# A change to a kernel

A Trainium2 kernel in raw Bass. Each change is traced through the code before it is run; then its result is given, and at the end why.

## The inputs

The reference program's inputs, by name, type and shape:

~~~text
L0_attn_hidden_states: float32 [2, 1024, 256]
L0_attn_W_attn: float32 [256, 768]
L0_attn_b_attn: float32 [768]
L0_attn_W_proj: float32 [256, 256]
L0_attn_b_proj: float32 [256]
L0_ffn_router_w: float32 [8, 256]
L0_ffn_wg: float32 [8, 256, 176]
L0_ffn_wu: float32 [8, 256, 176]
L0_ffn_wd: float32 [8, 176, 256]
L0_ffn_sg: float32 [256, 352]
L0_ffn_su: float32 [256, 352]
L0_ffn_sd: float32 [352, 256]
L1_attn_x_r: float32 [1, 1, 256]
L1_attn_x_w: float32 [1, 1, 256]
L1_attn_x_k: float32 [1, 1, 256]
L1_attn_x_v: float32 [1, 1, 256]
L1_attn_x_a: float32 [1, 1, 256]
L1_attn_x_g: float32 [1, 1, 256]
L1_attn_w0: float32 [1, 1, 256]
L1_attn_w1: float32 [256, 64]
L1_attn_w2: float32 [64, 256]
L1_attn_a0: float32 [1, 1, 256]
L1_attn_a1: float32 [256, 64]
L1_attn_a2: float32 [64, 256]
L1_attn_v0: float32 [1, 1, 256]
L1_attn_v1: float32 [256, 32]
L1_attn_v2: float32 [32, 256]
L1_attn_g1: float32 [256, 128]
L1_attn_g2: float32 [128, 256]
L1_attn_k_k: float32 [1, 1, 256]
L1_attn_k_a: float32 [1, 1, 256]
L1_attn_r_k: float32 [4, 64]
L1_attn_W_r: float32 [256, 256]
L1_attn_W_k: float32 [256, 256]
L1_attn_W_v: float32 [256, 256]
L1_attn_W_o: float32 [256, 256]
L1_attn_gn_scale: float32 [4, 64]
L1_attn_gn_offset: float32 [4, 64]
L1_ffn_Wg: float32 [2, 256]
L1_ffn_W0a: float32 [512, 256]
L1_ffn_b0a: float32 [512]
L1_ffn_W0b: float32 [256, 512]
L1_ffn_b0b: float32 [256]
L1_ffn_W1a: float32 [512, 256]
L1_ffn_b1a: float32 [512]
L1_ffn_W1b: float32 [256, 512]
L1_ffn_b1b: float32 [256]
~~~

## The kernel

This version passes the check below. Parts that the changes do not touch are left out, as marked.

~~~python
from contextlib import ExitStack
import numpy as np
import concourse.bass as bass
from concourse import mybir
ALU = mybir.AluOpType
ACT = mybir.ActivationFunctionType
AX = mybir.AxisListType
F32 = mybir.dt.float32
BF16 = mybir.dt.bfloat16
ds = bass.ds
P = 128
B, S, E = 2, 1024, 256
TILES = B * S // P
TPB = S // P
EH = E // P
# ... lines 16 to 18 left out
GPB = HEADS // GROUP
SLOPE = 2.0 ** (-8.0 / HEADS)
NEG = -1e30
# ... lines 22 to 36 left out
    def wait(self, mark=None):
# ... lines 38 to 44 left out
def layernorm_stats(nc, tag, x, stats, mean, rstd, eps, taken=True):
    with ExitStack() as ctx:
        sb = lambda n, s, d=F32: ctx.enter_context(nc.sbuf_tensor(tag + n, s, d))
        sem = lambda n: ctx.enter_context(nc.semaphore(tag + n))
        half, diff, var, std = (sb(n, [P, TILES]) for n in ("half", "diff", "var", "std"))
        chain_s, var_ready, std_ready = sem("chain"), sem("var_ready"), sem("std_ready")
        with nc.Block() as block:
            @block.vector
            def _(dve):
# ... lines 54 to 65 left out
                dve.scalar_tensor_tensor(var[:, :], var[:, :], 1.0 / E, diff[:, :], ALU.mult,
                                         ALU.add).then_inc(var_ready, 1)
# ... lines 68 to 77 left out
BUFS = 3
# ... lines 79 to 82 left out
UNIT_FEATURES = 2 * HD
STACK_DMAS = 2 * PRODUCTS + 1
def load_stack(sp, u, qt, kt, qparts, kparts, qrows16, stack_loaded):
    b, at, buf = u // GPB, (u % GPB) * UNIT_FEATURES, u % BUFS
    for r in range(PRODUCTS):
        sp.dma_start(qt[buf][r::PLACES, :, :], qparts[at:at + UNIT_FEATURES, :, QPART[r], b, :]
                     ).then_inc(stack_loaded[buf], 16)
        sp.dma_start(kt[buf][r::PLACES, :, :], kparts[at:at + UNIT_FEATURES, :, KPART[r], b, :]
                     ).then_inc(stack_loaded[buf], 16)
    sp.dma_start(qt[buf][EDGE::PLACES, :, :], qrows16[:, :, :]).then_inc(stack_loaded[buf], 16)
def project_qkv(nc, x, x_loaded, ident_loaded, w_loaded, edge_loaded, stats, mean, rstd, eps, ident, w, b_turned, b_v,
                krows, qflags, qrows16, qparts, kparts, v, qt, kt, stack_loaded):
    with ExitStack() as ctx:
        sb = lambda n, s, d=F32: ctx.enter_context(nc.sbuf_tensor("qkv_" + n, s, d))
        ps = lambda n, s, d=F32: ctx.enter_context(nc.psum_tensor("qkv_" + n, s, d))
        sem = lambda n: ctx.enter_context(nc.semaphore("qkv_" + n))
        half, diff, var, std = (sb(n, [P, TILES]) for n in ("half", "diff", "var", "std"))
# ... lines 100 to 113 left out
        with nc.Block() as block:
            @block.vector
            def _(dve):
                c = Chain(dve, chain_s)
                dve.memset(eps[:, :], EPS)
                for buf in range(BUFS):
                    dve.memset(qt[buf][:, :, :], 0.0).then_inc(cleared, 1)
# ... lines 121 to 124 left out
                def moments(n):
# ... lines 126 to 132 left out
                    dve.scalar_tensor_tensor(var[:, t], var[:, t], 1.0 / E, diff[:, t], ALU.mult,
                                             ALU.add).then_inc(var_ready, 1)
# ... lines 135 to 143 left out
                def evict(n):
                    for i, side in enumerate(SIDES):
# ... lines 146 to 148 left out
                        dve.scalar_tensor_tensor(rest[i][:, :], p_qk[i][:, :], b_turned[:, i:i + 1], part(side, 0, n),
                                                 ALU.add, ALU.subtract).then_inc(rest_ready, 1)
                    for j in range(2):
                        dve.wait_ge(v_ready, 2 * n + j + 1)
                        t = 4 * (n % CPS) + 2 * j
                        dve.tensor_tensor(v[:, 0, (n // CPS) * GPB:(n // CPS + 1) * GPB, t:t + 2, :].rearrange("p g t c -> p t g c"),
                                          p_v[j][:, :].rearrange("p (t g c) -> p t g c", t=2, g=GPB),
                                          b_v[:, :].rearrange("p (g c) -> p g c", g=GPB).unsqueeze(1).to_broadcast(
                                              [P, 2, GPB, GROUP * HD]), ALU.add).then_inc(v_used, 1)
# ... lines 158 to 165 left out
                dve.tensor_scalar(w[:, :, 0:E], w[:, :, 0:E], HD ** -0.5, None, ALU.mult).then_inc(scaled, 1)
# ... lines 167 to 178 left out
            def _(act):
# ... lines 180 to 183 left out
                def take(n):
                    for h in range(EH):
# ... lines 186 to 188 left out
                        act.copy(xt[n % 2][:, h, :], p_turn[h][:, :]).then_inc(xt_ready, 1)
                def mid(n, i):
                    act.wait_ge(rest_ready, 4 * n + i + 1)
                    act.copy(part(SIDES[i], 1, n), rest[i][:, :]).then_inc(mid_ready, 1)
# ... lines 193 to 214 left out
            def _(pool):
                for buf in range(BUFS):
                    pool.memset(kt[buf][:, :, :], 0.0).then_inc(cleared, 1)
# ... lines 218 to 228 left out
            def _(pe):
# ... lines 230 to 247 left out
                def values(n):
                    for j in range(2):
                        if n:
                            pe.wait_ge(v_used, 2 * (n - 1) + j + 1)
                        for t in range(2):
                            for h in range(EH):
                                mm = pe.matmul(p_v[j][:, t * E:(t + 1) * E], xt[n % 2][:, h, (2 * j + t) * P:(2 * j + t + 1) * P],
                                               w[:, h, 2 * E:3 * E], start=h == 0 and t == 0, stop=h == EH - 1,
                                               skip_group_check=True)
# ... lines 257 to 272 left out
            def _(sp):
                sp.wait_ge(cleared, 2 * BUFS)
                sp.wait_ge(edge_ready, 2)
                for buf in range(BUFS):
                    sp.dma_start(kt[buf][EDGE::PLACES, :, :], krows16[:, :, :]).then_inc(edge_done, 16)
# ... lines 278 to 353 left out
        after = [n for n, e in enumerate(part) if e[0] in ("scores", "pv", "out")]
# ... lines 355 to 380 left out
def attention_phase(nc, ident, ident16, causal16, anticausal16, abias, shift0, qparts, kparts, v, qrows16, qt, kt,
                    stack_loaded, attn):
    with ExitStack() as ctx:
        sb = lambda n, s, d=F32: ctx.enter_context(nc.sbuf_tensor("at_" + n, s, d))
        ps = lambda n, s, d=F32: ctx.enter_context(nc.psum_tensor("at_" + n, s, d))
        sem = lambda n: ctx.enter_context(nc.semaphore("at_" + n))
# ... lines 387 to 426 left out
        def wait_bank(pe, ev, n, u, third):
            bank = ring_bank(ev[n], third)
# ... lines 429 to 438 left out
        def tensor_slot(pe, u, third, turn, kind):
            ev, now = slot_events(kind), third
            for n, e in enumerate(ev):
                if in_ring(e):
                    wait_bank(pe, ev, n, u, third)
                    bank = p_ring[ring_bank(e, third)]
# ... lines 445 to 506 left out
        def scalar_slot(act, u, third, turn, kind):
            ev = slot_events(kind)
            for n, e in enumerate(ev):
# ... lines 510 to 524 left out
                elif e[0] == "take":
                    act.wait_ge(s["pv_done"], (u - e[2]) * NS + (NS if e[1] else LAST0 + 1))
                    act.copy(ot[:, :], p_out[:, :]).then_inc(s["out_taken"], 1)
        def vector_slot(dve, u, third, turn, kind):
            ev = slot_events(kind)
            for n, e in enumerate(ev):
                if e[0] == "fill":
                    _, pair, f = e[1:]
                    (_, where, first), h = FILLS[f // 2], 2 * pair + f % 2
                    bank = p_ring[ring_bank(e, third)]
# ... lines 535 to 544 left out
                    dve.tensor_reduce(dst, src, AX.X, ALU.max).then_inc(s["fill_used"], 1)
                elif e[0] == "max":
                    pair = e[1]
                    dve.wait_ge(s["fill_used"], ring_place(ev, n - 1, u))
                    dve.tensor_reduce(row_max[:, 2 * pair:2 * pair + 2, :].rearrange("p h (j e) -> p h e j", e=2),
                                      block_max[:, 2 * pair:2 * pair + 2, :].rearrange(
                                          "p h (e j c) -> p h e j c", e=2, j=TPB // 2),
                                      AX.X, ALU.max).then_inc(s["max_ready"], 1)
                elif e[0] == "out":
                    bank = p_ring[ring_bank(e, third)]
# ... lines 555 to 625 left out
def project_attention(nc, attn, x, bias, ident, w, stats):
    with ExitStack() as ctx:
        sb = lambda n, s, d=F32: ctx.enter_context(nc.sbuf_tensor("pa_" + n, s, d))
        ps = lambda n, s, d=F32: ctx.enter_context(nc.psum_tensor("pa_" + n, s, d))
        sem = lambda n: ctx.enter_context(nc.semaphore("pa_" + n))
# ... lines 631 to 638 left out
        with nc.Block() as block:
            @block.gpsimd
            def _(pool):
                pool.sem_inc(turn_psum, B)
                pool.sem_inc(proj_used, B)
                with pool.Fori(0, TPB) as t:
                    for b in range(B):
# ... lines 646 to 649 left out
                        pool.tensor_tensor(x_tile(t, b), x_tile(t, b), bias[:, :], ALU.add).then_inc(biased, 1)
# ... lines 651 to 683 left out
def normalise_and_turn(nc, tag, x, mean, rstd, ident, xt):
    with ExitStack() as ctx:
        sb = lambda n, s, d=F32: ctx.enter_context(nc.sbuf_tensor(tag + n, s, d))
        ps = lambda n, s, d=F32: ctx.enter_context(nc.psum_tensor(tag + n, s, d))
        sem = lambda n: ctx.enter_context(nc.semaphore(tag + n))
# ... lines 689 to 691 left out
        with nc.Block() as block:
# ... lines 693 to 715 left out
            def _(act):
                with act.Fori(0, TILES // 8) as r:
                    for j in range(4):
                        act.wait_ge(turned, r * 4 + j + 5)
                        first = 1 + 2 * (j % 2) * P
                        act.copy(xt[:, :, ds(r * 2 + j // 2, 1), first:first + 2 * P].rearrange("p h r c -> p (h r) c"),
                                 p_turn[j][:, :].rearrange("p (h c) -> p h c", h=EH)).then_inc(taken, 1)
EXPERTS, TOPK, HIDDEN, SHARED_HIDDEN = 8, 2, 176, 352
# ... lines 724 to 728 left out
def router_phase(nc, xt, wr, ident, ident16, priority, gates_t):
    with ExitStack() as ctx:
        sb = lambda n, s, d=F32: ctx.enter_context(nc.sbuf_tensor("ro_" + n, s, d))
        ps = lambda n, s, d=F32: ctx.enter_context(nc.psum_tensor("ro_" + n, s, d))
        sem = lambda n: ctx.enter_context(nc.semaphore("ro_" + n))
# ... lines 734 to 745 left out
        with nc.Block() as block:
# ... lines 747 to 764 left out
            def _(act):
                act.wait_ge(logits_ready, 1)
                act.copy(logits_t[:, :, :], p_logits[0:EXPERTS, :, :]).then_inc(logits_in, 1)
# ... lines 768 to 772 left out
            def _(dve):
                c = Chain(dve, chain_s)
                w = {n: t[:, :, :] for n, t in work.items()}
                tok = p_tok[:, 0:TILES * EXPERTS].rearrange("p (t e) -> p t e", e=EXPERTS)
# ... lines 777 to 787 left out
                dve.tensor_tensor(w["shifted"], tok, rows("top"), ALU.subtract).then_inc(shifted_ready, 1)
# ... lines 789 to 806 left out
def moe_phase(nc, x, xt, gates_t, select, w_gate, w_up, w_down, stats):
    with ExitStack() as ctx:
        sb = lambda n, s, d=F32: ctx.enter_context(nc.sbuf_tensor("moe_" + n, s, d))
        ps = lambda n, s, d=F32: ctx.enter_context(nc.psum_tensor("moe_" + n, s, d))
        sem = lambda n: ctx.enter_context(nc.semaphore("moe_" + n))
# ... lines 812 to 820 left out
        with nc.Block() as block:
# ... lines 822 to 859 left out
            def _(dve):
                dve.sem_inc(down_used, 1)
                with dve.Fori(0, NB) as n:
# ... lines 863 to 876 left out
                    dve.tensor_tensor(tiles, p_down[:, :, :], tiles, ALU.add).then_inc(down_used, 1)
# ... lines 878 to 880 left out
RH, RN = 4, 64
L = 64
# ... lines 883 to 887 left out
def time_mix_phase(nc, xt, vec, weights, head_spread, head_columns, head_ones, chunk_carry, out):
    with ExitStack() as ctx:
        sb = lambda n, s, d=F32: ctx.enter_context(nc.sbuf_tensor("tm_" + n, s, d))
        ps = lambda n, s, d=F32: ctx.enter_context(nc.psum_tensor("tm_" + n, s, d))
        sem = lambda n: ctx.enter_context(nc.semaphore("tm_" + n))
# ... lines 893 to 920 left out
        with nc.Block() as block:
            @block.vector
            def _(dve):
# ... lines 924 to 932 left out
                def step(front, back):
                    m, n = front, back
                    def mix(i):
# ... lines 936 to 938 left out
                        for h in range(EH):
                            ins = dve.scalar_tensor_tensor(
# ... lines 941 to 978 left out
                    if n is not None:
                        c.wait()
                        for h in range(EH):
                            ins = dve.scalar_tensor_tensor(coef[:, h, :], half_of("rt", h, n), v_("r_k", h),
# ... lines 983 to 1027 left out
            def tensor_step(pe, m, n):
                def first(i):
# ... lines 1030 to 1088 left out
            def scalar_step(act, m, n):
# ... lines 1090 to 1094 left out
                def take(i, dst, bias=None):
# ... lines 1096 to 1099 left out
                    if bias is None:
                        act.copy(blk(dst, m), p_full[i % 2][:, :, :]).then_inc(s["full_used"], 1)
# ... lines 1102 to 1105 left out
                if n is not None:
# ... lines 1107 to 1109 left out
                    for h in range(EH):
                        ins = act.activation(down[:, h, :, 1:], cum[:, h, :].rearrange("p (c l) -> p c l", l=L),
# ... lines 1112 to 1114 left out
                if m is not None:
                    low(0, low_w, ACT.Tanh)
                    low(1, low_a, None)
                    take(0, "bonus", "w0")
# ... lines 1119 to 1124 left out
                    take(2, "gt")
                    take(3, "rt")
                    take(4, "vt")
                    take(5, "kt")
            @block.scalar
            def _(act):
                rounds(scalar_step)(act)
LEVELS = [1 << i for i in range(L.bit_length() - 1)]
HALF_CHUNKS = P // L
def marks_of(*names):
    return {n: i + 1 for i, n in enumerate(names)} | {"each": len(names)}
INNER = [m for m in LEVELS if m > 1]
PE_MARKS = marks_of("turn", "a1", "a2", "a3", "w0", *[f"{k}{m}" for m in INNER for k in ("z", "xz", "zy")
# ... lines 1138 to 1146 stand in the diff
    with ExitStack() as ctx:
        sb = lambda n, s, d=F32: [ctx.enter_context(nc.sbuf_tensor(f"rc_{n}{b}", s, d)) for b in range(B)]
        sem = lambda n: [ctx.enter_context(nc.semaphore(f"rc_{n}{b}")) for b in range(B)]
        bank = [ctx.enter_context(nc.psum_tensor(f"rc_bank{b}", [P, 4, 512], F32)) for b in range(B)]
        bt, kt, vt = sb("bt", [P, EH, P]), sb("kt", [P, EH, P]), sb("vt", [P, EH, P])
        ar = sb("ar", [P, EH, 2 * P])
        tok_b, tok_k, tok_v = sb("tok_b", [P, E]), sb("tok_k", [P, E]), sb("tok_v", [P, E])
        aw = sb("aw", [P, RH, 2 * RN])
        ab = sb("ab", [P, 2, EH, 2, L])
        ak = sb("ak", [P, 2, EH, 2, L])
        X, Y, Z = sb("X", [P, RH, L]), sb("Y", [P, RH, L]), sb("Z", [P, RH, L])
        ta = sb("ta", [P, EH, 2, P])
        rh, y_own = sb("rh", [P, EH, P]), sb("y_own", [P, EH, P])
        gh = [sb(f"gh{c}_", [P, EH, 2, RN]) for c in range(2)]
        state = [sb(f"state{c}_", [P, EH, RN]) for c in range(2)]
        made, dve_did, act_did, staged = sem("made"), sem("dve_did"), sem("act_did"), sem("staged")
        y1_made = sem("y1_made")
# ... lines 1164 to 1168 left out
        def pe_wait(pe, t, b, dve=None, act=None):
            if dve:
                pe.wait_ge(dve_did[b], t * DVE_MARKS["each"] + DVE_MARKS[dve])
            if act:
                pe.wait_ge(act_did[b], t * ACT_MARKS["each"] + ACT_MARKS[act])
# ... lines 1174 to 1177 left out
        def decay_at(t, b, c):
            return ds(t * HALF_CHUNKS + (b * S // L + c), 1)
        def rounds(stages, carried):
            def program(eng):
                def run(t, skip, only):
                    for stage in stages:
                        if not (skip and stage in carried) and not (only and stage not in carried):
                            for b in range(B):
                                stage(t, b)
                run(0, True, False)
                for t in range(1, TPB):
                    run(t, False, False)
                run(TPB, False, True)
            return program
        def heads():
            return [(h, h // 2, h % 2) for h in range(RH)]
        def head_rows(par):
# ... lines 1195 to 1200 stand in the diff
            @block.tensor
            def _(pe):
                def turn(t, b):
                    pe.wait_ge(staged[b], t + 1)
                    if t:
                        pe.wait_ge(dve_did[b], t * DVE_MARKS["each"])
                        pe.wait_ge(act_did[b], t * ACT_MARKS["each"])
                    for n, (a, c) in enumerate(((bt, kt), (ar, vt))):
                        for h in range(EH):
                            pe.transpose(bank[b][:, n, h * P:(h + 1) * P], a[b][:, h, 0:P], ident[:, :])
                            mm = pe.transpose(bank[b][:, n, (2 + h) * P:(3 + h) * P], c[b][:, h, :], ident[:, :])
                    mm.then_inc(made[b], 1)
                def against_own(rows_of, banks, width, rhs):
                    def stage(t, b):
                        for half in range(EH):
                            for par, c in ((0, 0), (1, 1), (1, 0), (0, 1)):
                                r, cols = head_rows(par), chunk_rows(c)
                                mm = pe.matmul(bank[b][cols, banks[par], half * width:(half + 1) * width],
                                               rows_of[b][r, half, cols], rhs(b, r, half, cols),
                                               start=True, stop=True, skip_group_check=True)
                        mm.then_inc(made[b], 1)
                    return stage
                def both(b, r, half, cols):
                    return ar[b][r, half, :].rearrange("p (k c) -> p k c", k=2)[:, :, cols]
                def a1(t, b):
                    against_own(bt, (2, 3), 2 * L, both)(t, b)
                def a2(t, b):
                    pe_wait(pe, t, b, act="tok")
                    against_own(kt, (0, 1), 2 * L, both)(t, b)
# ... lines 1230 to 1271 stand in the diff
                        for par, c in ((0, 0), (1, 1), (1, 0), (0, 1)):
                            r, own = chunk_rows(c), head_rows(par)
                            mm = pe.matmul(bank[b][own, c, half * L:(half + 1) * L], ta[b][r, half, 0, own],
                                           ab[b][r, par, half, 1, :], start=True, stop=True, skip_group_check=True)
                    mm.then_inc(made[b], 1)
                def yv(t, b):
                    for half in range(EH):
                        for part in range(2):
                            for par, c in ((0, 0), (1, 1), (1, 0), (0, 1)):
                                r, own, h = chunk_rows(c), head_rows(par), 2 * half + par
                                lhs, rhs = ((ta[b][r, half, 1, own], ab[b][r, par, half, 1, :]),
                                            (tok_v[b][r, h * RN:(h + 1) * RN], ak[b][r, par, half, 1, :]))[part]
                                mm = pe.matmul(bank[b][own, 2 + c, half * L:(half + 1) * L], lhs, rhs,
                                               start=part == 0, stop=part == 1, skip_group_check=True)
                    mm.then_inc(made[b], 1)
                def gh_(c):
                    def stage(t, b):
                        if c == 0:
                            pe_wait(pe, t, b, dve="r")
                        r = chunk_rows(c)
                        for half in range(EH):
                            at = half * 2 * RN
                            for step in range(3):
                                for par in range(2):
                                    own, h = head_rows(par), 2 * half + par
                                    cols = slice(h * RN, (h + 1) * RN)
                                    lhs, rhs = ((ta[b][r, half, 0, own], tok_b[b][r, cols]),
                                                (tok_b[b][r, cols], ta[b][r, half, 1, own]),
                                                (tok_k[b][r, cols], tok_v[b][r, cols]))[step]
                                    col = at + (RN if step else 0)
                                    mm = pe.matmul(bank[b][own, c, col:col + RN], lhs, rhs, start=step < 2, stop=step != 1,
                                                   skip_group_check=True)
                        mm.then_inc(made[b], 1)
                    return stage
                def ys(c):
                    def stage(t, b):
                        if c == 0:
                            if last(t):
                                pe.wait_ge(dve_did[b], t * DVE_MARKS["each"])
                            else:
                                pe_wait(pe, t, b, act="w0")
                            pe.wait_ge(hop_done[b], (t - 1) * HOP_DONE["each"] + 1)
                        else:
                            hop_wait(pe, hop_done, HOP_DONE, t, b, "s0")
                        for half in range(EH):
                            for par in range(2):
                                own = head_rows(par)
                                mm = pe.matmul(bank[b][own, 0, half * P + c * L:half * P + (c + 1) * L],
                                               state[c][b][own, half, :], rh[b][own, half, c * L:(c + 1) * L],
                                               start=True, stop=True, skip_group_check=True)
                        mm.then_inc(hop_made[b], 1)
                    return stage
                def hop(c):
                    def stage(t, b):
                        for half in range(EH):
                            for par in range(2):
                                own = head_rows(par)
                                mm = pe.matmul(bank[b][own, 0, EH * P + half * RN:EH * P + (half + 1) * RN],
                                               gh[c][b][own, half, 0, :], state[c][b][own, half, :],
                                               start=True, stop=True, skip_group_check=True)
                        mm.then_inc(hop_made[b], 1)
                    return stage
# ... lines 1334 to 1340 stand in the diff
            @block.vector
            def _(dve):
                def did(b, ins):
                    ins.then_inc(dve_did[b], 1)
                def own(t, b, name):
                    dve.wait_ge(dve_did[b], t * DVE_MARKS["each"] + DVE_MARKS[name])
                def need(t, b, name):
                    dve.wait_ge(made[b], t * PE_MARKS["each"] + PE_MARKS[name])
                def masked(stage_name, dst, banks):
                    def stage(t, b):
                        need(t, b, stage_name)
                        did(b, dve.tensor_tensor(
                            dst[b][:, :, :, :, :].rearrange("p q h k l -> p q h (k l)"),
                            bank[b][:, banks, 0:EH * 2 * L].rearrange("p q (h c) -> p q h c", h=EH),
                            masks[:, :].unsqueeze(1).unsqueeze(1).to_broadcast([P, 2, EH, 2 * L]), ALU.mult))
                    return stage
                def x1(t, b):
                    need(t, b, "a3")
                    did(b, dve.tensor_tensor(
                        X[b][:, :, :].rearrange("p (h q) c -> p q h c", q=2),
                        bank[b][:, 2:4, 0:EH * L].rearrange("p q (h c) -> p q h c", h=EH),
# ... lines 1362 to 1379 stand in the diff
                    did(b, dve.tensor_tensor(
                        rh[b][:, :, :].rearrange("p h (c l) -> p h c l", l=L),
                        bank[b][:, 0:2, 0:EH * L].rearrange("p c (h l) -> p h c l", h=EH),
                        src("rt", t, b).rearrange("p h (c l) -> p h c l", l=L), ALU.add))
                def gh_(c):
                    def stage(t, b):
                        need(t, b, f"gh{c}")
                        made_here = bank[b][:, c, 0:EH * 2 * RN].rearrange("p (h k c) -> p h k c", h=EH, k=2)
                        did(b, dve.tensor_tensor(gh[c][b][:, :, 0, :], made_here[:, :, 0, :],
                                                 eye[:, :].unsqueeze(1).to_broadcast([P, EH, RN]), ALU.add))
                        did(b, dve.tensor_tensor(gh[c][b][:, :, 1, :], made_here[:, :, 1, :],
                                                 flat(data["chunk_decay"])[:, :, decay_at(t, b, c)].to_broadcast([P, EH, RN]),
                                                 ALU.mult))
                    return stage
                def advance(c):
                    def stage(t, b):
                        hop_wait(dve, hop_made, HOP_MADE, t, b, f"hop{c}")
                        for half in range(EH):
                            dve.scalar_tensor_tensor(
                                state[1 - c][b][:, half, :], bank[b][:, 0, EH * P + half * RN:EH * P + (half + 1) * RN],
                                flat(data["chunk_decay"])[:, half, decay_at(t - 1, b, c)], gh[c][b][:, half, 1, :],
                                ALU.mult, ALU.add).then_inc(hop_done[b], 1)
                        if c == 1:
                            dve.wait_ge(act_did[b], t * ACT_MARKS["each"])
                            dve.tensor_tensor(flat(yt)[:, :, ds((t - 1) * P + b * S, P)],
                                              bank[b][:, 0, 0:2 * P].rearrange("p (h c) -> p h c", h=EH),
                                              y_own[b][:, :, :], ALU.add).then_inc(y_out[b], 1)
                    return stage
# ... lines 1408 to 1417 stand in the diff
            @block.scalar
            def _(act):
                def need(t, b, name):
                    act.wait_ge(made[b], t * PE_MARKS["each"] + PE_MARKS[name])
                def tok(t, b):
# ... lines 1423 to 1440 stand in the diff
                    act.copy(y_own[b][:, :, :].rearrange("p h (c l) -> p h c l", l=L),
# ... lines 1442 to 1448 stand in the diff
            def _(pool):
                def stage(t, b):
                    pool.tensor_copy(ar[b][:, :, 0:P], src("at", t, b))
                    pool.tensor_copy(ar[b][:, :, P:2 * P], src("rt", t, b))
                    pool.tensor_copy(vt[b][:, :, :], src("vt", t, b))
                    pool.tensor_copy(kt[b][:, :, :], src("kt", t, b))
                    pool.tensor_copy(bt[b][:, :, :], src("bt", t, b)).then_inc(staged[b], 1)
                for b in range(B):
                    pool.memset(state[0][b][:, :, :], 0.0).then_inc(hop_done[b], 1)
                    stage(0, b)
                def y1(t, b):
# ... lines 1460 to 1470 stand in the diff
                for b in range(B):
                    y1(0, b)
                for t in range(TPB - 1):
                    for b in range(B):
                        pool.wait_ge(made[b], t * PE_MARKS["each"] + PE_MARKS["a3"])
                        stage(t + 1, b)
                    for b in range(B):
                        y1(t + 1, b)
def gate_and_project(nc, data, vec, w, x, stats):
    with ExitStack() as ctx:
        sb = lambda n, s, d=F32: ctx.enter_context(nc.sbuf_tensor("gp_" + n, s, d))
        ps = lambda n, s, d=F32: ctx.enter_context(nc.psum_tensor("gp_" + n, s, d))
        sem = lambda n: ctx.enter_context(nc.semaphore("gp_" + n))
        gated = [sb(f"gated{i}", [P, EH, TB]) for i in range(2)]
        p_proj = [ps(f"p_proj{i}", [P, TB // P, E]) for i in range(2)]
# ... lines 1486 to 1491 left out
        with nc.Block() as block:
            @block.vector
            def _(dve):
                dve.sem_inc(proj_ready, 2)
                with dve.Fori(0, NB // 2) as r:
                    for i in range(2):
                        n = r * 2 + i
                        dve.wait_ge(proj_ready, r * 2 + i + 1)
                        for h in range(EH):
                            dve.scalar_tensor_tensor(gated[i][:, h, :], rows("yt", h, n), v_("gn_scale", h),
                                                     rows("bonus", h, n), ALU.mult, ALU.add).then_inc(scaled_ready, 1)
                        for h in range(EH):
                            dve.wait_ge(scaled_ready, (r * 2 + i) * EH + h + 1)
                            dve.scalar_tensor_tensor(gated[i][:, h, :], gated[i][:, h, :], v_("gn_offset", h),
                                                     rows("gt", h, n), ALU.add, ALU.mult).then_inc(gated_ready, 1)
                    for i in range(2):
                        dve.wait_ge(proj_ready, r * 2 + i + 3)
                        tiles = x[:, ds((r * 2 + i) * (TB // P), TB // P), :]
                        dve.tensor_tensor(tiles, p_proj[i][:, :, :], tiles, ALU.add).then_inc(proj_used, 1)
# ... lines 1511 to 1528 left out
def switch_phase(nc, xt, w_switch, ident, masks):
    with ExitStack() as ctx:
        sb = lambda n, s, d=F32: ctx.enter_context(nc.sbuf_tensor("sw_" + n, s, d))
        ps = lambda n, s, d=F32: ctx.enter_context(nc.psum_tensor("sw_" + n, s, d))
        sem = lambda n: ctx.enter_context(nc.semaphore("sw_" + n))
        logits_t = sb("logits_t", [2, NB, TB])
        tok = sb("tok", [P, TILES, 2])
# ... lines 1536 to 1539 left out
        with nc.Block() as block:
# ... lines 1541 to 1553 left out
            def _(act):
                act.wait_ge(logits_ready, 1)
                act.copy(logits_t[:, :, :], p_logits[0:2, :, :]).then_inc(logits_in, 1)
# ... lines 1557 to 1564 left out
def switched_ffn_phase(nc, x, xt, masks, w_in, b_in, w_out, b_out, out):
    with ExitStack() as ctx:
        sb = lambda n, s, d=F32: ctx.enter_context(nc.sbuf_tensor("ff_" + n, s, d))
        ps = lambda n, s, d=F32: ctx.enter_context(nc.psum_tensor("ff_" + n, s, d))
        sem = lambda n: ctx.enter_context(nc.semaphore("ff_" + n))
# ... lines 1570 to 1576 left out
        with nc.Block() as block:
# ... lines 1578 to 1585 left out
            def _(pe):
                pe.sem_inc(out_used, 2)
                with pe.Fori(0, NB) as n:
                    def out(m):
# ... lines 1590 to 1593 left out
                        for t in range(TPN):
                            mm = pe.matmul(p_out[e][:, t, :], hidden[m % 2][:, t * P:(t + 1) * P], w_out[:, m, :],
                                           start=m % FT == 0 and t % 2 == 0, stop=m % FT == FT - 1,
                                           skip_group_check=True)
# ... lines 1598 to 1661 left out
def two_blocks_program(nc, d, out):
    with ExitStack() as ctx:
        def sb_in(scope):
            return lambda n, s, dt=F32: scope.enter_context(nc.sbuf_tensor(n, s, dt))
        sb, sem = sb_in(ctx), lambda n: ctx.enter_context(nc.semaphore(n))
# ... lines 1667 to 1669 left out
        ident, ident16 = sb("ident", [P, P]), sb("ident16", [P, P], BF16)
# ... lines 1671 to 1759 left out
        with ExitStack() as recurrence:
            sbr = sb_in(recurrence)
            chunk_masks, level_masks, level1_t, eye = (
# ... lines 1763 to 1780 left out
def shape_constants():
# ... lines 1782 to 1793 left out
    level1_t = (i // 2 == j // 2) & (j % 2 == 1) & (i % 2 == 0)
    hidden_slice = np.minimum(np.arange(WIDTH) // HIDDEN, EXPERTS)
    select = np.tile(hidden_slice[None] == np.arange(SLICES)[:, None], (3, 1))
    consts = dict(
        ident=np.eye(P), causal=np.where(col <= row, 0, NEG), anticausal=np.where(row <= col, 0, NEG),
# ... lines 1799 to 1844 left out
~~~

## The check

Each version is built for the chip and then run in the instruction-level simulator with its race detector on. The run must end, and the outputs must be finite and agree with the reference within bounds. A version can fail by a data race, a semaphore race, a deadlock, NaN or inf, wrong values, a read of memory that it has not written, or a refusal by the build. The simulator fills memory that was never written with NaN and refuses most reads of bytes that still belong to an earlier tile.

## Change 1, to the kernel above

~~~diff
--- before.py
+++ after.py
@@ -1138,9 +1138,9 @@
                                                       if not (k == "xz" and m == INNER[-1])],
                     "ta", "r", "yv", "gh0", "gh1")
 DVE_MARKS = marks_of("a1", "a2", "x1m", "x1",
-                     *[f"{k}{m}" for m in INNER for k in ("z", "x", "y") if not (k == "x" and m == INNER[-1])],
-                     "r", "g0", "d0", "g1", "d1")
-ACT_MARKS = marks_of("tok", "w0", "ta", "yp")
+                     *[f"{k}{m}" for m in INNER for k in ("z", "y")], "r", "g0", "d0", "g1", "d1")
+ACT_MARKS = marks_of("tok", "w0", *[f"x{m}" for m in INNER[:-1]], "ta", "yp")
+ZCOL = 3 * P
 HOP_MADE = marks_of("ys0", "hop0", "ys1", "hop1")
 HOP_DONE = marks_of("s0a", "s0", "s1a", "s1")
 def recurrence_phase(nc, data, ident, masks, level_masks, level1_t, eye, yt):
@@ -1195,6 +1195,10 @@
             return slice(par * RN, par * RN + RN)
         def chunk_rows(c):
             return slice(c * L, (c + 1) * L)
+        def crossed_rows(par, c):
+            return chunk_rows(c if par == 0 else 1 - c)
+        def four_tiles():
+            return [(2 * half + par, half, par, c) for half in range(EH) for par, c in ((0, 0), (0, 1), (1, 1), (1, 0))]
         def over_heads(mask):
             return mask.unsqueeze(1).to_broadcast([P, RH, mask.shape[-1]])
         with nc.Block() as block:
@@ -1230,42 +1234,61 @@
                 def a3(t, b):
                     pe_wait(pe, t, b, dve="a1")
                     against_own(ar, (2, 3), L, lambda b, r, half, cols: bt[b][r, half, cols])(t, b)
-                def per_head(n, lhs, rhs, width=L):
+                def w0(t, b):
+                    pe_wait(pe, t, b, dve="a2")
+                    for h, half, par, c in four_tiles():
+                        r = chunk_rows(c)
+                        mm = pe.matmul(bank[b][crossed_rows(par, c), par, half * RN:(half + 1) * RN], ak[b][r, par, half, 0, :],
+                                       tok_v[b][r, h * RN:(h + 1) * RN], start=True, stop=True, skip_group_check=True)
+                    mm.then_inc(made[b], 1)
+                def z(m):
                     def stage(t, b):
-                        for h, half, par in heads():
-                            for c in range(HALF_CHUNKS):
-                                r = chunk_rows(c)
-                                mm = pe.matmul(bank[b][r, n, h * width:(h + 1) * width], lhs(b, r, h, half, par),
-                                               rhs(b, r, h), start=True, stop=True, skip_group_check=True)
+                        if m == INNER[0]:
+                            pe_wait(pe, t, b, dve="x1")
+                        else:
+                            pe_wait(pe, t, b, act=f"x{m // 2}")
+                        for h, half, par, c in four_tiles():
+                            r = chunk_rows(c)
+                            mm = pe.matmul(bank[b][crossed_rows(par, c), par, ZCOL + half * L:ZCOL + (half + 1) * L],
+                                           ab[b][r, par, half, 0, :], X[b][r, h, :], start=True, stop=True, skip_group_check=True)
                         mm.then_inc(made[b], 1)
                     return stage
-                def w0(t, b):
-                    pe_wait(pe, t, b, dve="a2")
-                    per_head(0, lambda b, r, h, half, par: ak[b][r, par, half, 0, :],
-                             lambda b, r, h: tok_v[b][r, h * RN:(h + 1) * RN])(t, b)
-                def z(m):
-                    def stage(t, b):
-                        pe_wait(pe, t, b, dve="x1" if m == 2 else f"x{m // 2}")
-                        per_head(1, lambda b, r, h, half, par: ab[b][r, par, half, 0, :],
-                                 lambda b, r, h: X[b][r, h, :])(t, b)
-                    return stage
+                def x_sum(t, b):
+                    for par in range(2):
+                        for c in range(HALF_CHUNKS):
+                            r = chunk_rows(c)
+                            pe.matmul(bank[b][r, 2 + par, 0:EH * L], ident[r, r], X[b][r, par::2, :],
+                                      start=True, stop=True, skip_group_check=True)
                 def xz(m):
                     def stage(t, b):
                         if m == INNER[0]:
-                            pe.wait_ge(y1_made[b], 2 * t + 2)
+                            pe.wait_ge(y1_made[b], 4 * t + 4)
                         pe_wait(pe, t, b, dve=f"z{m}")
-                        per_head(2, lambda b, r, h, half, par: Y[b][r, h, :], lambda b, r, h: Z[b][r, h, :])(t, b)
+                        for h, half, par, c in four_tiles():
+                            r = crossed_rows(par, c)
+                            mm = pe.matmul(bank[b][chunk_rows(c), 2 + par, half * L:(half + 1) * L], Y[b][r, h, :], Z[b][r, h, :],
+                                           start=False, stop=True, skip_group_check=True)
+                        mm.then_inc(made[b], 1)
                     return stage
                 def zy(m):
                     def stage(t, b):
-                        pe_wait(pe, t, b, dve=f"z{m}")
-                        per_head(3, lambda b, r, h, half, par: Z[b][r, h, :], lambda b, r, h: Y[b][r, h, :])(t, b)
+                        pe_wait(pe, t, b, dve=f"z{m}", act="w0" if m == INNER[0] else None)
+                        for h in range(RH):
+                            for c in range(HALF_CHUNKS):
+                                r = chunk_rows(c)
+                                mm = pe.matmul(bank[b][r, 1, h * L:(h + 1) * L], Z[b][r, h, :], Y[b][r, h, :],
+                                               start=True, stop=True, skip_group_check=True)
+                        mm.then_inc(made[b], 1)
                     return stage
                 def ta_(t, b):
                     if t:
                         pe.wait_ge(y_out[b], t)
                     pe_wait(pe, t, b, dve=f"y{INNER[-1]}", act="w0")
-                    per_head(0, lambda b, r, h, half, par: Y[b][r, h, :], lambda b, r, h: aw[b][r, h, :], 2 * RN)(t, b)
+                    for h, half, par, c in four_tiles():
+                        r = crossed_rows(par, c)
+                        mm = pe.matmul(bank[b][chunk_rows(c), par, half * 2 * RN:(half + 1) * 2 * RN], Y[b][r, h, :], aw[b][r, h, :],
+                                       start=True, stop=True, skip_group_check=True)
+                    mm.then_inc(made[b], 1)
                 def r_(t, b):
                     pe_wait(pe, t, b, act="ta")
                     for half in range(EH):
@@ -1334,7 +1357,8 @@
                 ys0, hop0, ys1, hop1 = ys(0), hop(0), ys(1), hop(1)
                 stages = [turn, a1, a2, a3, w0]
                 for m in INNER:
-                    stages += [z(m), zy(m)] if m == INNER[-1] else [z(m), xz(m), zy(m)]
+                    stages += [z(m), x_sum] if m == INNER[0] else [z(m)]
+                    stages += [zy(m)] if m == INNER[-1] else [xz(m), zy(m)]
                     stages += {INNER[0]: [ys0, hop0], INNER[2]: [ys1, hop1]}.get(m, [])
                 stages += [ta_, r_, yv, gh_(0), gh_(1)]
                 rounds(stages, (ys0, hop0, ys1, hop1))(pe)
@@ -1362,18 +1386,19 @@
                         level_masks[:, 0, :].unsqueeze(1).unsqueeze(1).to_broadcast([P, 2, EH, L]), ALU.mult))
                     own(t, b, "x1m")
                     did(b, dve.tensor_tensor(X[b][:, :, :], X[b][:, :, :], over_heads(eye[:, :]), ALU.add))
-                def per_head(b, n):
-                    return bank[b][:, n, 0:RH * L].rearrange("p (h c) -> p h c", h=RH)
                 def z(m):
                     def stage(t, b):
                         need(t, b, f"z{m}")
-                        did(b, dve.tensor_tensor(Z[b][:, :, :], per_head(b, 1),
-                                                 over_heads(level_masks[:, LEVELS.index(m), :]), ALU.mult))
+                        did(b, dve.tensor_tensor(
+                            Z[b][:, :, :].rearrange("p (h q) c -> p q h c", q=2),
+                            bank[b][:, 0:2, ZCOL:ZCOL + EH * L].rearrange("p q (h c) -> p q h c", h=EH),
+                            level_masks[:, LEVELS.index(m), :].unsqueeze(1).unsqueeze(1).to_broadcast([P, 2, EH, L]), ALU.mult))
                     return stage
-                def grow(kind, buf, n, m):
+                def y(m):
                     def stage(t, b):
-                        need(t, b, {"x": "xz", "y": "zy"}[kind] + str(m))
-                        did(b, dve.tensor_tensor(buf[b][:, :, :], per_head(b, n), buf[b][:, :, :], ALU.add))
+                        need(t, b, f"zy{m}")
+                        did(b, dve.tensor_tensor(Y[b][:, :, :], bank[b][:, 1, 0:RH * L].rearrange("p (h c) -> p h c", h=RH),
+                                                 Y[b][:, :, :], ALU.add))
                     return stage
                 def r_(t, b):
                     need(t, b, "r")
@@ -1408,10 +1433,7 @@
                 adv0, adv1 = advance(0), advance(1)
                 stages = [masked("a1", ab, slice(2, 4)), masked("a2", ak, slice(0, 2)), x1]
                 for m in INNER:
-                    stages.append(z(m))
-                    if m != INNER[-1]:
-                        stages.append(grow("x", X, 2, m))
-                    stages.append(grow("y", Y, 3, m))
+                    stages += [z(m), y(m)]
                     stages += {INNER[0]: [adv0], INNER[2]: [adv1]}.get(m, [])
                 stages += [r_, gh_(0), gh_(1)]
                 rounds(stages, (adv0, adv1))(dve)
@@ -1423,18 +1445,27 @@
                     need(t, b, "turn")
                     act.copy(tok_b[b][:, :], bank[b][:, 0, 0:E])
                     act.copy(tok_k[b][:, :], bank[b][:, 0, E:2 * E])
-                    act.copy(aw[b][:, :, 0:RN], bank[b][:, 1, 0:E].rearrange("p (h c) -> p h c", h=RH))
+                    a_turned = bank[b][:, 1, 0:E].rearrange("p (h q c) -> p h q c", q=2, c=RN)
+                    act.copy(aw[b][:, 0::2, 0:RN], a_turned[:, :, 0, :])
+                    for c in range(HALF_CHUNKS):
+                        act.copy(aw[b][crossed_rows(1, c), 1::2, 0:RN], a_turned[chunk_rows(c), :, 1, :])
                     act.copy(tok_v[b][:, :], bank[b][:, 1, E:2 * E]).then_inc(act_did[b], 1)
                 def w0(t, b):
                     need(t, b, "w0")
-                    act.copy(aw[b][:, :, RN:2 * RN], bank[b][:, 0, 0:E].rearrange("p (h c) -> p h c", h=RH)
-                             ).then_inc(act_did[b], 1)
+                    act.copy(aw[b][:, :, RN:2 * RN].rearrange("p (h q) c -> p q h c", q=2),
+                             bank[b][:, 0:2, 0:EH * RN].rearrange("p q (h c) -> p q h c", h=EH)).then_inc(act_did[b], 1)
+                def x_(m):
+                    def stage(t, b):
+                        need(t, b, f"xz{m}")
+                        act.copy(X[b][:, :, :].rearrange("p (h q) c -> p q h c", q=2),
+                                 bank[b][:, 2:4, 0:EH * L].rearrange("p q (h c) -> p q h c", h=EH)).then_inc(act_did[b], 1)
+                    return stage
                 def ta_(t, b):
                     need(t, b, "ta")
                     for half in range(EH):
                         ins = act.copy(ta[b][:, half, :, :].rearrange("p k (q c) -> p q k c", q=2),
-                                       bank[b][:, 0, half * 2 * P:(half + 1) * 2 * P].rearrange(
-                                           "p (q k c) -> p q k c", q=2, k=2))
+                                       bank[b][:, 0:2, half * P:(half + 1) * P].rearrange(
+                                           "p q (k c) -> p q k c", k=2))
                     ins.then_inc(act_did[b], 1)
                 def y_(t, b):
                     need(t, b, "yv")
@@ -1442,7 +1473,7 @@
                              bank[b][:, 2:4, 0:EH * L].rearrange("p c (h l) -> p h c l", h=EH)
                              ).then_inc(act_did[b], 1)
                 for t in range(TPB):
-                    for stage in (tok, w0, ta_, y_):
+                    for stage in (tok, w0, *[x_(m) for m in INNER[:-1]], ta_, y_):
                         for b in range(B):
                             stage(t, b)
             @block.gpsimd
@@ -1460,11 +1491,14 @@
                     pool.wait_ge(dve_did[b], t * DVE_MARKS["each"] + DVE_MARKS["a1"])
                     if t:
                         pool.wait_ge(made[b], (t - 1) * PE_MARKS["each"] + PE_MARKS["ta"])
-                    pool.tensor_tensor(
-                        Y[b][:, :, :].rearrange("p (h q) c -> p q h c", q=2), ab[b][:, :, :, 0, :],
-                        level1_t[:, :].unsqueeze(1).unsqueeze(1).to_broadcast([P, 2, EH, L]), ALU.mult
-                        ).then_inc(y1_made[b], 1)
-                    pool.wait_ge(y1_made[b], 2 * t + 1)
+                    pool.tensor_tensor(Y[b][:, 0::2, :], ab[b][:, 0, :, 0, :],
+                                       level1_t[:, :].unsqueeze(1).to_broadcast([P, EH, L]), ALU.mult).then_inc(y1_made[b], 1)
+                    for c in range(HALF_CHUNKS):
+                        r = chunk_rows(c)
+                        pool.wait_ge(y1_made[b], 4 * t + 1 + c)
+                        pool.tensor_tensor(Y[b][crossed_rows(1, c), 1::2, :], ab[b][r, 1, :, 0, :],
+                                           level1_t[r, :].unsqueeze(1).to_broadcast([L, EH, L]), ALU.mult).then_inc(y1_made[b], 1)
+                    pool.wait_ge(y1_made[b], 4 * t + 3)
                     pool.tensor_tensor(Y[b][:, :, :], Y[b][:, :, :],
                                        over_heads(eye[:, :]), ALU.add
                                        ).then_inc(y1_made[b], 1)
~~~

### Trace

1. Hunks in order.
- Marks: DVE_MARKS loses the x marks (each = 19: a1 1, a2 2, x1m 3, x1 4, z2 5, y2 6, z4 7, y4 8, … z32 13, y32 14, r 15 … d1 19). ACT_MARKS gains x2..x16 (each = 8: tok 1, w0 2, x2 3, x4 4, x8 5, x16 6, ta 7, yp 8). ZCOL = 384. PE_MARKS is unchanged.
- Helpers crossed_rows, four_tiles.
- PE: w0 writes banks 0/1 cols 0:128; z writes banks 0/1 cols 384:512; new x_sum seeds banks 2/3 cols 0:128; xz accumulates there with start=False; zy moves to bank 1 cols 0:256; ta_ writes banks 0/1 cols 0:256; y1_made wait becomes 4t+4.
- PE stage list: x_sum after z2 only.
- DVE: z reads banks 0:2 at ZCOL; grow is replaced by y (bank 1); the X update is gone.
- ACT: tok splits the aw copy; w0 and ta_ read banks 0:2; new x_ copies banks 2:4 into X.
- Pool: y1 has four increments on y1_made, odd heads crossed.

2. Counts. PE increments made once each for z, xz, zy; x_sum has none and has no mark. DVE stages a1, a2, x1 (two), ten z/y, r, four gh: 19. ACT: tok, w0, four x_, ta_, y_: 8. Pool y1: 1 + 2 + 1 = 4 per t, so the values 4t+1, 4t+2, 4t+3, 4t+4 match the waits; t = 7 ends at 32. Each pool instruction waits on the one before, so every value has a single source. All four counters agree.

3. Deadlock? PE order per round: turn, a1, a2, a3, w0, z2, x_sum, xz2, zy2, ys0, hop0, z4, … z4 waits ACT x2, which needs made xz2, issued earlier. zy2 waits ACT w0, which needs made w0. xz2 waits y1_made 4t+4; pool y1(t) needs DVE a1(t) and made ta(t-1), both ahead of xz2 in PE order. Every wait points backwards in PE order.

4. Row tiles in one bank. The Trainium skill, "PSUM — Partial Sum Buffer", states that two TensorE writes from different row tiles of one tiling mode into one bank × quadrant collide. Each [P, 4, 512] fp32 slice n is one 2 KiB bank. w0 and z, order (par,c) = (0,0),(0,1),(1,1),(1,0): row tile c, output bank par, rows crossed. Bank 0 rows 0:64 ← tile 0, rows 64:128 ← tile 1; bank 1 rows 0:64 ← tile 1, rows 64:128 ← tile 0. The mapping repeats for half 1. xz and ta_: bank par (or 2+par), rows c, tile crossed; also one tile per bank × quadrant within the stage. Across stages, x_sum writes bank 3 rows 0:64 from tile 0 and xz2 writes it from tile 1. Between them stands `pe_wait(pe, t, b, dve=f"z{m}")`, which follows completion of z2, not of x_sum. For b = 1, x_sum's (par 1, c 0) matmul is followed by one more x_sum matmul and eight xz2(b=0) matmuls. No semaphore covers the pair, so it is a possible collision. Likewise z2 bank 1 rows 0:64 (tile 1) and zy2 (tile 0): zy2 waits DVE z2, which needs made z2, and that orders them.

5. Bank 1, zy(m) write against DVE z(m) read: `pe_wait(dve=f"z{m}")` orders it. zy2 against ACT w0's read of bank 1 cols 0:128: `act="w0"` orders it.

6. Banks 0/1, ACT w0 read against PE z2 write. ACT w0: `need(t, b, "w0")`, then reads `bank[b][:, 0:2, 0:EH * RN]`, all 128 partitions. PE z2 waits only `pe_wait(pe, t, b, dve="x1")`, then writes `bank[b][crossed_rows(par, c), par, ZCOL + …]`. DVE x1 needs made a3, which comes before w0; no wait on act w0 lies on that path. At t = 0, b = 0: made[0] reaches 5, ACT begins its copy, while PE runs w0(b=1) and then z2(b=0) once dve_did[0] ≥ 4. Is the column split 0:128 against 384:512 enough? The same PSUM page says a TensorE write and a ScalarE read in one bank × quadrant collide even at disjoint columns. In the passing code w0 used bank 0 and z bank 1. Now both share banks 0 and 1 with nothing ordering them. DVE z2's read of banks 0:2 (needs made 6) is unordered with ACT w0's read too, and that page counts read against read as a collision.

7. Bank 1, z(m) write against DVE y(m/2) read. DVE y2 reads `bank[b][:, 1, 0:RH * L]` after made zy2. PE z4 writes bank 1 cols 384:512 after `act=f"x{m // 2}"` only. ACT x2 needs made xz2, which precedes zy2. For t ≥ 1, ys0 waits hop_done (t-1)·4+1, met in the previous round, so it adds no order. y2 and z4 therefore overlap freely on bank 1; the same holds for z8, z16, z32. Formerly y read bank 3 and z wrote bank 1. For z8, ys1's hop_wait is in lines left out.

8. Bank 0, carried stages at t ≥ 1. hop0 writes cols 256:384 and DVE adv0 reads them after hop0; z4 then writes bank 0 cols 384:512 with no wait on hop_done. This is a third unordered bank pair.

9. Banks 2/3. x_sum overwrites cols 0:128, which DVE x1m read; z2's wait on x1 precedes it in PE order. xz4 writes after z4's wait on ACT x2, so ACT's read is finished. yv follows r_'s wait on ACT ta, which comes after x16 in ACT's queue. Accumulation: each x_sum matmul with start=True clears only its bank × two quadrants and sets bits on cols 0:128; xz adds in those columns, and nothing with start=True touches banks 2/3 until yv. PSUM holds X1 + YZ2 + …, the same sum grow formed.

10. SBUF orders. ACT x2 writes X, which z2 and x_sum read; it waits made xz2, a later matmul. The Trainium skill, "TensorE: Matmul & The Clock Gate", says matmuls end in program order, which covers both reads. xz(m) reads Y after DVE z(m), which sits behind y(m/2) on DVE; DVE y(m) writes Y after zy(m), which follows xz(m). tok writes aw[:, 1::2, 0:RN] on rows 64:128 then 0:64, and even heads on all rows, so ta_ reads written bytes.

11. Layout. Odd heads of Z, Y and aw are crossed; X is not. xz takes Y, Z at crossed rows to output rows c; zy keeps rows; ta_ uncrosses. level_masks and eye are applied over all 128 rows, right if both halves hold the same pattern; those lines are left out. ACT and Pool operands start at partitions 0 or 64 with input and output differing; Pool touches SBUF only, and its two inputs share r. Whether the builder accepts the shifted Pool output, the Trainium skill does not say.

12. Weighing. Counts, deadlock and values show no fault in the printed lines. A build refusal of the partition-shifted copies is possible but rests on unknown behaviour. The missing order in step 6 exists on every schedule, first at t = 0 between ACT w0 and PE z2 or DVE z2 on banks 0/1; steps 7, 8 and 4 follow later. The columns are disjoint, so a check by bytes alone might miss it, but a bank conflict counts as a race. The forecast is a PSUM bank race.

Verdict before the run: it fails with a data race (chance of passing: 27 in 100).

### Result

The version failed with a data race.

~~~text
PsumBankConflict: PSUM bank conflict (core 0): PE WRITE(rc_bank0) and the earlier Activation READ(rc_bank0) both use PSUM bank 0, partitions 0-31, and nothing orders them: the earlier instruction is Activation instruction #600 and engine PE is only synchronized with Activation instructions through #599.
Prior Instruction I-12177 : ACT TensorCopy wait:S[rc_made0]>=5 out=[dt.float32@rc_aw0_set+64:[[512, 128], [128, 2], [256, 2], [1, 64]]] in=[dt.float32@rc_bank0_set:[[2048, 128], [512, 2], [1, 128]]]  update:S[rc_act_did0]++1
Current Instruction I-7421 :  PE Matmult wait:S[rc_dve_did0]>=4 out=[dt.float32@rc_bank0_set+384:[[2048, 64], [1, 64]]] in=[dt.float32@rc_X0_set:[[256, 64], [1, 64]], dt.float32@rc_ab0_set:[[512, 64], [1, 64]]] start_tensor_calc=True stop_tensor_calc=True tile_size=(64, 64) tile_position=(0, 0) 
~~~

## Trying a fix

Step 6 found it: PE waits only `rc_dve_did0 >= 4`, while I-12177 still reads bank 0 for `w0`. The repair must order every new sharer: `w0` before `z2`, plus the pairs of steps 7, 8 and 4, including `adv1` before `z16`.

~~~diff
--- before.py
+++ after.py
@@ -1245,7 +1245,11 @@
                     def stage(t, b):
                         if m == INNER[0]:
-                            pe_wait(pe, t, b, dve="x1")
+                            pe_wait(pe, t, b, dve="x1", act="w0")
                         else:
-                            pe_wait(pe, t, b, act=f"x{m // 2}")
+                            pe_wait(pe, t, b, dve=f"y{m // 2}", act=f"x{m // 2}")
+                        if t and m == INNER[1]:
+                            pe.wait_ge(hop_done[b], (t - 1) * HOP_DONE["each"] + HOP_DONE["s0"] + 1)
+                        if t and m == INNER[3]:
+                            pe.wait_ge(y_out[b], t)
                         for h, half, par, c in four_tiles():
                             r = chunk_rows(c)
@@ -1255,4 +1259,5 @@
                     return stage
                 def x_sum(t, b):
+                    pe_wait(pe, t, b, dve="x1")
                     for par in range(2):
                         for c in range(HALF_CHUNKS):
@@ -1358,5 +1363,5 @@
                 stages = [turn, a1, a2, a3, w0]
                 for m in INNER:
-                    stages += [z(m), x_sum] if m == INNER[0] else [z(m)]
+                    stages += [x_sum, z(m)] if m == INNER[0] else [z(m)]
                     stages += [zy(m)] if m == INNER[-1] else [xz(m), zy(m)]
                     stages += {INNER[0]: [ys0, hop0], INNER[2]: [ys1, hop1]}.get(m, [])
~~~

Banks 0 and 1 gain an ordered handover before each `z`: ACT `w0`, DVE `y`, `adv0` by `hop_done` at 4(t-1)+3, `adv1` by `y_out` at t. With `x_sum` ahead of `z2`, the DVE `z2` mark that `xz2` awaits covers it. Every new wait names work whose PE inputs come earlier, so no cycle appears, and no count changes. The risks left are a hidden layout error in the crossed heads and left-out lines; they weigh little. Chance of passing: 85 in 100.

The patched version passed the check.

The run confirms that the waits order every pair the check follows, with `x_sum`'s accumulation kept; it was not run on a chip. The patch cures the fault. It gives up the overlap of `z(2)` with the `w0` copy and of later `z` stages with `y` and the `advance` reads. `act="w0"` in `zy` is now redundant. An increment on the last matmul of `x_sum`, with a wait for it in front of `xz(2)`, could replace its move. No hunk was tested alone.

## Why change 1 failed

The rule is the one that step 6 takes from the PSUM page: a TensorE write and another engine's read on one bank × quadrant collide even at disjoint columns. In the original kernel `w0` used bank 0 and `z` bank 1, which kept them apart. A chip is harmed when the two overlap: that page reports `PSUM_COLLISION`, status 1004, and wrong data for colliding reads.

The trace in hindsight. Step 6 decided it. One remark in step 7 is wrong: it links `ys1` to `z8`, but `INNER[2]` is 8, so `ys1` is issued after `zy8` and stands before `z16`. The step's main point does not rest on it. Step 2 goes too far in saying that each Pool instruction waits on the one before: the first of each `y1(t)` with t ≥ 1 has no wait on `y1_made`, and its order comes through `made` of `ta(t-1)`, which follows `xz2(t-1)` and its wait for 4t. The counts hold. Step 4 leaves out a pair of row tiles: `zy2` writes bank 1 rows 0:64 from tile 0, and `z4` writes them from tile 1 with no wait that covers `zy2`. The patch's wait on DVE `y2` orders that pair as well. The failing run settles two doubts: between two engines in PSUM the check works by bank and quadrant, so disjoint bytes do not escape it, and the build accepted the partition-shifted ScalarE and Pool writes. The patched version keeps the crossed layout, with `level_masks` and `eye` over all 128 rows, and the `x_sum` accumulation, and its values agree with the reference; that bears out steps 9 and 11. The pairs of steps 4, 7 and 8 were mended in the same patch, so no run shows whether the check would have reported each of them. Steps 7 (`hop_wait`) and 11 (the masks) rested partly on left-out lines.

To carry over. When a change moves a matmul's output into free columns of a PSUM bank already in use, list every ScalarE or VectorE read or write of that bank × quadrant, and every matmul into it from another row tile, and find the semaphore wait or chain of waits that orders each one against the new write; disjoint columns do not separate them.
